# A change to a kernel

A Trainium2 kernel in raw Bass. Each change is traced through the code before it is run; then its result is given, and at the end why.

## The inputs

From the reference program:

~~~python
kernel_name = 'mk_seq_preln_d1_jaxref_r8_e69fda'
_drawn_inputs = setup_inputs
def setup_inputs(seed: int=0):
    np.random.seed(seed)
    _w = jnp.asarray
    def _L0_attn_setup():
        import jax, jax.numpy as jnp
        import numpy as np
        B, S, D_IN, D_OUT = (4, 256, 256, 256)
        key = jax.random.key(seed)
        k1, k2, k3, k4 = jax.random.split(key, 4)
        x = jax.random.normal(k1, (B, S, D_IN), dtype=jnp.float32)
        scale = 1.0 / np.sqrt(D_IN)
        Wq = jax.random.normal(k2, (D_IN, D_OUT), dtype=jnp.float32) * scale
        Wk = jax.random.normal(k3, (D_IN, D_OUT), dtype=jnp.float32) * scale
        Wv = jax.random.normal(k4, (D_IN, D_OUT), dtype=jnp.float32) * scale
        return {'x': x, 'Wq': Wq, 'Wk': Wk, 'Wv': Wv}
    _L0_attn_in = _L0_attn_setup()
    def _L0_ffn_setup():
        import jax, jax.numpy as jnp
        import numpy as np
        B, S, H = (4, 128, 256)
        E = 16
        K = 2
        I = 128
        N_SHARED = 2
        I_SHARED = I * N_SHARED
        RATIO = 0.1
        EPS = 1e-09
        def _swiglu(x, wg, wu, wd):
            return jax.nn.silu(x @ wg) * (x @ wu) @ wd
        key = jax.random.key(seed)
        ks = jax.random.split(key, 9)
        scale = 0.02
        x = jax.random.normal(ks[0], (B, S, H), dtype=jnp.float32)
        centroids = jax.random.normal(ks[1], (E, H), dtype=jnp.float32)
        gate_bias = jnp.zeros((E,), dtype=jnp.float32)
        wg_s = jax.random.normal(ks[2], (H, I_SHARED), dtype=jnp.float32) * scale
        wu_s = jax.random.normal(ks[3], (H, I_SHARED), dtype=jnp.float32) * scale
        wd_s = jax.random.normal(ks[4], (I_SHARED, H), dtype=jnp.float32) * scale
        wg = jax.random.normal(ks[5], (E, H, I), dtype=jnp.float32) * scale
        wu = jax.random.normal(ks[6], (E, H, I), dtype=jnp.float32) * scale
        wd = jax.random.normal(ks[7], (E, I, H), dtype=jnp.float32) * scale
        return {'x': x, 'centroids': centroids, 'gate_bias': gate_bias, 'wg_s': wg_s, 'wu_s': wu_s, 'wd_s': wd_s, 'wg': wg, 'wu': wu, 'wd': wd}
    _L0_ffn_in = _L0_ffn_setup()
    _d = {'L0_attn_x': _L0_attn_in['x'], 'L0_attn_Wq': _L0_attn_in['Wq'], 'L0_attn_Wk': _L0_attn_in['Wk'], 'L0_attn_Wv': _L0_attn_in['Wv'], 'L0_ffn_centroids': _L0_ffn_in['centroids'], 'L0_ffn_gate_bias': _L0_ffn_in['gate_bias'], 'L0_ffn_wg_s': _L0_ffn_in['wg_s'], 'L0_ffn_wu_s': _L0_ffn_in['wu_s'], 'L0_ffn_wd_s': _L0_ffn_in['wd_s'], 'L0_ffn_wg': _L0_ffn_in['wg'], 'L0_ffn_wu': _L0_ffn_in['wu'], 'L0_ffn_wd': _L0_ffn_in['wd']}
    _x0 = _d['L0_attn_x']
    _d['L0_attn_x'] = jax.random.normal(jax.random.fold_in(jax.random.key(seed), 1), (4, 512, 256), dtype=_x0.dtype)
    del _x0
    return _d
def setup_inputs(seed=0):
    import zlib
    import numpy as np
    out = dict(_drawn_inputs(seed))
    spreads = {'L0_ffn_gate_bias': (0.0, 0.8)}
    factors = {'L0_ffn_centroids': 8.0,
     'L0_ffn_wg_s': 8.0,
     'L0_ffn_wu_s': 8.0,
     'L0_ffn_wd_s': 8.0,
     'L0_ffn_wg': 6.837,
     'L0_ffn_wu': 6.769,
     'L0_ffn_wd': 6.769}
    for name, (base, spread) in spreads.items():
        noise = np.random.default_rng([zlib.crc32(name.encode()), seed]).standard_normal(out[name].shape)
        drawn = base * np.exp(spread * noise) if base else spread * noise
        out[name] = jnp.asarray(drawn.astype(out[name].dtype))
    for name, factor in factors.items():
        out[name] = (out[name] * factor).astype(out[name].dtype)
    return out
~~~

## The kernel

This version passes the check below. Parts that the changes do not touch are left out, as marked.

~~~python
from contextlib import ExitStack
import concourse.bass as bass
from concourse import mybir
P = 128
ALU = mybir.AluOpType
ACT = mybir.ActivationFunctionType
AX = mybir.AxisListType.X
F32 = mybir.dt.float32
F32R = mybir.dt.float32r
BF16 = mybir.dt.bfloat16
U32 = mybir.dt.uint32
I32 = mybir.dt.int32
LEAST_LOGIT = -87.0
LN_EPS = 1e-5
GATE_EPS = 1e-9
SHARED_RATIO = 0.1
MASKED = -1e30
RING = 8
ID_BITS = 4
IDS = 8
def block_causal_attention_and_moe(
    nc: bass.Bass, x, Wq, Wk, Wv, centroids, gate_bias, wg_s, wu_s, wd_s, wg, wu, wd, out
):
    B, S, D = x.shape
    E, _, I = wg.shape
    TILES = B * S // P
    BT = S // P
    KC = D // P
    HALVES = wg_s.shape[1] // I
    assert D == 256 and I == P and BT == 4 and E == 16 and HALVES == 2
    SCALE = float(D) ** -0.5
    EXPERT_TILES = 2 * TILES + E
    ROUTED = EXPERT_TILES - 1
    WORDS = EXPERT_TILES // IDS
    LIST_TILES = TILES + 1
    IDLE_TILES = EXPERT_TILES - 2 * TILES
    LIST_ROWS = LIST_TILES * P
    ROW = D + 2
    WE = KC * 2 * I + D
    CT = 2
    CHUNKS = TILES // CT
    RESULTS = 2 * TILES * P
    expert_rows = nc.dram_tensor("expert_rows", (E * LIST_ROWS + IDLE_TILES * P, ROW), F32, kind="Internal").ap()
    expert_out = nc.dram_tensor("expert_out", (RESULTS, D), F32, kind="Internal").ap()
    ctx = ExitStack()
    with ctx:
        def sb(name, shape, dt=F32):
            return ctx.enter_context(nc.sbuf_tensor(name, shape, dt))
        def sem(name):
            return ctx.enter_context(nc.semaphore(name))
        res = sb("res", [P, TILES, D])
        rows = sb("rows", [P, 2, BT, ROW])
        wv_raw = rows[:, 0].rearrange("p t r -> p (t r)")[:, 0:KC * D].rearrange("p (c n) -> p c n", c=KC)
        cen_raw = rows[:, 1].rearrange("p t r -> p (t r)")[0:E, 0:D]
        padding = rows[:, 0, BT - 1, :]
# ... lines 56 to 79 left out
        rsum = sb("rsum", [P, BT])
        rinv = sb("rinv", [P, BT])
        en = sb("en", [P, BT, E])
        logit = sb("logit", [P, BT, E])
        bias_all = sb("bias_all", [P, E])
        result_row = sb("result_row", [P, 2, BT], U32)
        iota_u = sb("iota_u", [P, EXPERT_TILES], I32)
        list_u = sb("list_u", [P, E], I32)
        ones_e = sb("ones_e", [P, E])
        weight = sb("weight", [P, 2, BT])
        list_at = sb("list_at", [P, E])
        aff = sb("aff", [P, BT, E])
        biased = sb("biased", [P, BT, E])
        top8 = sb("top8", [P, BT, 8])
        top8_at = sb("top8_at", [P, BT, 8], U32)
        top_at = sb("top_at", [P, 2, BT])
        iota_f = sb("iota_f", [P, EXPERT_TILES])
        hot = sb("hot", [P, 2, BT, E])
        picked = sb("picked", [P, 2, BT, E])
# ... lines 99 to 107 left out
        with ExitStack() as attention:
            def asb(name, shape, dt=F32):
                return attention.enter_context(nc.sbuf_tensor(name, shape, dt))
# ... lines 111 to 119 left out
            v_lo = asb("v_lo", [P, BT, D], F32R)
            pT_hi = asb("pT_hi", [P, 2, S], F32R)
            pT_lo = asb("pT_lo", [P, 2, S], F32R)
            x2T_hi, x2T_lo = pT_hi, pT_lo
            logit_T = xn[0:E, 0:2, :].rearrange("p t d -> p (t d)")
            hs_hi = asb("hs_hi", [P, HALVES, S], F32R)
            hs_lo = asb("hs_lo", [P, HALVES, S], F32R)
            hs = asb("hs", [P, HALVES, S])
            wqk_raw = probs[:].rearrange("p w (c n) -> p w c n", c=KC)
        template = sb("template", [P, ROW])
        cnt = sb("cnt", [P, E])
        cnt_i = sb("cnt_i", [P, E], I32)
        tiles_f = sb("tiles_f", [P, E])
        ends = sb("ends", [P, E])
        gap = sb("gap", [P, E])
        pad_at = sb("pad_at", [P, E], U32)
        past = sb("past", [1, EXPERT_TILES, E])
        skipped = sb("skipped", [1, EXPERT_TILES, E])
        tile_f = sb("tile_f", [1, EXPERT_TILES])
        tile_at = sb("tile_at", [1, EXPERT_TILES], U32)
        tile_expert = sb("tile_expert", [1, EXPERT_TILES])
        digit = sb("digit", [1, IDS])
        shifted = sb("shifted", [1, WORDS, IDS])
        half_f = sb("half_f", [1, 2, WORDS])
        half_u = sb("half_u", [1, 2, WORDS], U32)
        word = sb("word", [1, WORDS], U32)
        ring = sb("ring", [P, RING, ROW])
        dest = sb("dest", [P, RING], U32)
# ... lines 148 to 156 left out
        bank = ctx.enter_context(nc.psum_tensor("bank", [P, 8, 512], F32))
# ... lines 158 to 160 left out
        filled = sem("filled")
# ... lines 162 to 178 left out
        pe_o = sem("pe_o"); d_rinv = sem("d_rinv"); d_o = sem("d_o")
        pe_x2T = sem("pe_x2T"); a_x2T = sem("a_x2T"); d_x2T = sem("d_x2T")
        pe_logit_T = sem("pe_logit_T"); a_logit_T = sem("a_logit_T"); pe_logit = sem("pe_logit"); d_logit = sem("d_logit"); a_en = sem("a_en")
        r_step = sem("r_step")
        ROUTE_STEPS = 14
        sum_step = sem("sum_step")
        sum_done = sem("sum_done")
        hot_done = sem("hot_done"); ranks = sem("ranks"); ranks_read = sem("ranks_read")
        slots_done = sem("slots_done"); weights_done = sem("weights_done")
        pads_done = sem("pads_done"); template_made = sem("template_made"); padded = sem("padded"); tiles_done = sem("tiles_done"); words_done = sem("words_done")
        sent = sem("sent")
        pe_g = sem("pe_g"); pe_u = sem("pe_u"); a_gs = sem("a_gs"); d_hs = sem("d_hs")
        a_hs = sem("a_hs"); hs_split = sem("hs_split"); pe_down = sem("pe_down"); d_shared = sem("d_shared")
        ld_t = [sem(f"ld_t{k}") for k in range(RING)]
        pe_t = sem("pe_t"); a_t = sem("a_t"); d_t = sem("d_t"); d_dest = sem("d_dest")
        pe_gu = sem("pe_gu"); a_silu = sem("a_silu"); d_h = sem("d_h")
        pe_hT = sem("pe_hT"); a_hT = sem("a_hT"); d_hT = sem("d_hT")
        pe_y = sem("pe_y"); a_y = sem("a_y")
        sc_y = [sem(f"sc_y{k}") for k in range(RING)]
# ... lines 198 to 202 left out
        out_chunks = out.rearrange("b (n t p) d -> (b n) p t d", t=CT, p=P)
        def need(eng, s, v):
            if v > 0:
                eng.wait_ge(s, v)
        def over_batches(body):
            for b in range(B):
                body(b, first=b == 0, last=b == B - 1)
        def pipelined(stages):
            for lag, f in stages:
                for j in range(max(lag, 0)):
                    f(j)
            for j in range(ROUTED + 2):
                for lag, f in stages:
                    if 0 <= j + lag < ROUTED:
                        f(j + lag)
        def split3(pe, acc, hi, lo, rhi, rlo, first, last):
            pe.matmul(acc, lo, rhi, start=first, stop=False)
            pe.matmul(acc, hi, rlo, start=False, stop=False)
            return pe.matmul(acc, hi, rhi, start=False, stop=last)
        SP_LISTS = 9
        def pad_lists(eng, first, end):
            eng.wait_ge(template_made, 1)
            eng.wait_ge(pads_done, 1)
            for e in range(first, end):
                row = eng.value_load(pad_at[0:1, e:e + 1], min_val=0, max_val=E * LIST_ROWS - P)
                eng.dma_start(expert_rows[bass.ds(row, P), :], template[:]).then_inc(padded, 16)
        STAT_TILES = [range(0, BT), range(BT, TILES - BT), range(TILES - BT, TILES)]
        block = ctx.enter_context(nc.Block())
        @block.sync
        def _(sp):
            sp.dma_start(res[:, 0:BT, :], x_v[0]).then_inc(ld_x[0], 16)
            for n, w in enumerate((Wq, Wk)):
                sp.dma_start(wqk_raw[:, n], w.rearrange("(c p) n -> p c n", p=P)).then_inc(ld_wqk, 16)
            sp.dma_start(wv_raw, Wv.rearrange("(c p) n -> p c n", p=P)).then_inc(ld_wv, 16)
            sp.dma_start(cen_raw, centroids).then_inc(ld_cen, 16)
            for b in range(1, B):
                sp.dma_start(res[:, b * BT:(b + 1) * BT, :], x_v[b]).then_inc(ld_x[b], 16)
            def gate_up(k, half):
                return w_raw[:, k, 0:KC * 2 * I].rearrange("p (c n) -> p c n", c=KC)[:, :, half * I:(half + 1) * I]
            for k in range(HALVES):
                for half, w in enumerate((wg_s, wu_s)):
                    sp.dma_start(gate_up(k, half), w[:, k * I:(k + 1) * I].rearrange("(c p) i -> p c i", p=P)).then_inc(ld_w[k], 16)
                sp.dma_start(w_raw[:, k, KC * 2 * I:WE], wd_s[k * I:(k + 1) * I, :]).then_inc(ld_w[k], 16)
            sp.dma_start(bias_all[:], gate_bias.rearrange("(a e) -> a e", a=1).broadcast_to([P, E])).then_inc(ld_bias, 16)
            sp.wait_ge(consts, 1)
            sp.dma_start(expert_rows[E * LIST_ROWS:, :].rearrange("(j p) r -> p j r", p=P),
                         padding.unsqueeze(1).broadcast_to([P, IDLE_TILES, ROW])).then_inc(filled, 16)
            for e in range(E):
                k = e % 2
                sp.wait_ge(w_lo_done, e + HALVES - 1)
                for half, w in enumerate((wg, wu)):
                    sp.dma_start(gate_up(k, half), w[e].rearrange("(c p) i -> p c i", p=P)).then_inc(ld_w[k], 16)
                sp.dma_start(w_raw[:, k, KC * 2 * I:WE], wd[e]).then_inc(ld_w[k], 16)
            pad_lists(sp, 0, SP_LISTS)
            def first_row(j):
                return sp.value_load(tile_at[0:1, j:j + 1], min_val=0, max_val=E * LIST_ROWS + IDLE_TILES * P - P)
            def load_tile(j, row):
                sp.dma_start(ring[:, j % RING, :], expert_rows[bass.ds(row, P), :]).then_inc(ld_t[j % RING], 16)
            sp.wait_ge(tiles_done, 1)
            first_rows = [first_row(j) for j in range(RING)]
            sp.wait_ge(filled, 16)
            sp.wait_ge(padded, 16 * E)
            sp.wait_ge(sent, 16 * 2 * TILES)
            for j in range(RING):
                load_tile(j, first_rows[j])
            for j in range(RING, ROUTED):
                row = first_row(j)
                sp.wait_ge(d_dest, 2 * (j - RING + 1))
                sp.wait_ge(pe_t, j - RING + 1)
                load_tile(j, row)
            for k in range(RING):
                sp.wait_ge(sc_y[k], 16 * len(range(k, ROUTED, RING)))
            for n in range(CHUNKS):
                if n >= 4:
                    sp.wait_ge(f_done, n - 3)
                sp.dma_start(both[:, n % 4], both_v[n]).then_inc(ld_both[n % 4], 16)
            sp.wait_ge(stored, 16 * CHUNKS)
        @block.gpsimd
        def _(pool):
            g = nc.gpsimd
            done = [0]
            def step(ins):
                done[0] += 1
                ins.then_inc(c_step, 1)
                pool.wait_ge(c_step, done[0])
            def make_padding(rows_):
                step(g.memset(rows_, 0.0))
                step(g.iota(rows_[:, D:D + 1].bitcast(U32), pattern=[[0, 1]], base=RESULTS, channel_multiplier=1))
# ... lines 291 to 293 left out
            step(g.memset(minus_half[:], -0.5))
            step(g.memset(mask_b[:], 0.0))
            step(g.affine_select(out=mask_b[:], in_=mask_b[:], compare_op=ALU.is_ge, fill=MASKED, base=0,
                                 pattern=[[-1, P]], channel_multiplier=1))
            step(g.memset(before_b[:], 1.0))
            step(g.affine_select(out=before_b[:], in_=before_b[:], compare_op=ALU.is_gt, fill=0.0, base=0,
                                 pattern=[[1, P]], channel_multiplier=-1))
            step(g.memset(ones_b[:], 1.0))
            make_padding(padding)
            step(g.iota(result_row[:], pattern=[[1, 2], [2 * P, BT]], base=0, channel_multiplier=2))
            step(g.iota(iota_u[:], pattern=[[1, EXPERT_TILES]], base=0, channel_multiplier=0))
            step(g.iota(list_u[:], pattern=[[LIST_ROWS, E]], base=0, channel_multiplier=0))
            step(g.tensor_copy(list_at[:], list_u[:]))
            step(g.tensor_copy(iota_f[:], iota_u[:]))
            step(g.memset(hot_sum[:], 0.0))
            step(g.memset(hot_b[:, BT, :], 0.0))
            step(g.tensor_copy(ident_b[:], ident[:]))
            g.memset(ones_e[:], 1.0).then_inc(consts, 1)
            def rsqrt(nth, tiles, mean_var, plus_eps, rs, mv_ready, added, ready):
                n = tiles.stop - tiles.start
                pool.wait_ge(mv_ready, nth + 1)
                g.tensor_scalar(plus_eps[:, tiles], mean_var[:, tiles, 1], LN_EPS, None, ALU.add).then_inc(added, 1)
                pool.wait_ge(added, nth + 1)
                g.tensor_tensor(rs[:, tiles], plus_eps[:, tiles], minus_half[:, 0:n], ALU.pow).then_inc(ready, 1)
            def weights_lo(s, e, k):
                pool.wait_ge(w_hi_done, s + 1)
                g.tensor_tensor(w_lo[:, e, :], w_raw[:, k, :], w_hi[:, e, :].bitcast(F32),
                                ALU.subtract).then_inc(w_lo_done, 1)
            def shared_lo(b):
                for half in range(HALVES):
                    pool.wait_ge(a_hs, HALVES * b + half + 1)
                    g.tensor_tensor(hs_lo[:, half, :], hs[:, half, :], hs_hi[:, half, :].bitcast(F32),
                                    ALU.subtract).then_inc(hs_split, 1)
            def name_rows(b):
                pool.wait_ge(filled, 16)
                pool.wait_ge(weights_done, b + 1)
                g.tensor_copy(rows[:, :, :, D].bitcast(U32), result_row[:]).then_inc(rows_named, 1)
                g.tensor_copy(rows[:, :, :, D + 1], weight[:]).then_inc(rows_named, 1)
                pool.wait_ge(rows_named, 3 * b + 2)
                g.tensor_scalar(result_row[:], result_row[:], float(2 * BT * P), None, ALU.add).then_inc(rows_named, 1)
            def send_rows(b):
                pool.wait_ge(rows_named, 3 * b + 3)
                pool.wait_ge(rows_copied, 2 * (b + 1))
                pool.wait_ge(slots_done, b + 1)
                for c in range(2):
                    for t in range(BT):
                        g.indirect_dma_start(expert_rows, bass.IndirectOffsetOnAxis(slot_u[:, c, t:t + 1], 0),
                                             rows[:, c, t, :], None).then_inc(sent, 16)
            def free_rows(b):
                pool.wait_ge(sent, 16 * 2 * BT * (b + 1))
                pool.sem_inc(rows_free, 1)
            pool.sem_inc(rows_free, 1)
# ... lines 346 to 357 left out
                rsqrt(b, slice(0, BT), mv2, veps2, rstd2, ln2_mv, ln2_ve, ln2_rstd)
                if last:
                    send_rows(b - 1)
                weights_lo(HALVES + BT * b + BT - 1, BT * b + BT - 1, (BT - 1) % 2)
                if not first and not last:
                    send_rows(b - 1)
                if not first:
                    free_rows(b - 1)
            over_batches(batch)
            pool.wait_ge(pe_logit, B)
            step(g.memset(template[:], 0.0))
            g.iota(template[:, D:D + 1].bitcast(U32), pattern=[[0, 1]], base=RESULTS, channel_multiplier=1).then_inc(template_made, 1)
            name_rows(B - 1)
            send_rows(B - 1)
            for j in range(ROUTED):
                k = j % RING
                pool.wait_ge(a_y, j + 1)
                g.indirect_dma_start(expert_out, bass.IndirectOffsetOnAxis(dest[:, k:k + 1], 0),
                                     y_sb[:, k, :], None, bounds_check=RESULTS - 1, oob_is_err=False).then_inc(sc_y[k], 16)
        @block.scalar
        def _(act):
            a = nc.scalar
            def weights_hi(s, e, k, nth):
                act.wait_ge(ld_w[k], 48 * (nth + 1))
                a.activation(w_hi[:, e, :], w_raw[:, k, :], ACT.Copy).then_inc(w_hi_done, 1)
            def transposed(b, made, mine, hi, at, freed, freed_at, chunks=range(KC)):
                need(act, freed, freed_at)
                for c in chunks:
                    act.wait_ge(made, KC * b + c + 1)
                    a.activation(hi[:, c, :], bank[:, at + c, :], ACT.Copy).then_inc(mine, 1)
            def copy_logits(b, at=4):
                act.wait_ge(pe_logit_T, b + 1)
                a.activation(logit_T, bank[0:E, at, :], ACT.Copy).then_inc(a_logit_T, 1)
            def gates(b):
                act.wait_ge(d_logit, b + 1)
                a.activation(en[:], logit[:], ACT.Exp, scale=-1.0).then_inc(a_en, 1)
            def copy_rows(b):
                act.wait_ge(filled, 16)
                act.wait_ge(rows_free, b + 1)
                act.wait_ge(ln2_done, BT * (b + 1))
                for c in range(2):
                    a.activation(rows[:, c, :, 0:D], x2[:], ACT.Copy).then_inc(rows_copied, 1)
            def shared_silu(b):
                for half in range(HALVES):
                    act.wait_ge(pe_g, HALVES * b + half + 1)
                    a.activation(hs[:, half, :], bank[:, half, :], ACT.Silu).then_inc(a_gs, 1)
            def shared_hi(b):
                for half in range(HALVES):
                    act.wait_ge(d_hs, HALVES * b + half + 1)
                    a.activation(hs_hi[:, half, :], hs[:, half, :], ACT.Copy).then_inc(a_hs, 1)
            def batch(b, first, last):
                need(act, pe_o, BT * b)
                for n in range(2):
                    act.wait_ge(pe_v, 2 * b + n + 1)
                    a.activation(v_hi[:, 2 * n:2 * n + 2, :].rearrange("p t d -> p (t d)"), bank[:, n, :],
                                 ACT.Copy).then_inc(a_v, 1)
                for m in range(KC):
                    act.wait_ge(pe_qT, KC * b + m + 1)
                    a.activation(qT_hi[:, m, :], bank[:, 2 + m, :], ACT.Copy).then_inc(a_qT, 1)
                if not first:
                    transposed(b - 1, pe_x2T, a_x2T, x2T_hi, 4, pe_o, BT * b)
                def exps(n):
                    i, cols = BT - 1 - n, (BT - n) * P
                    act.wait_ge(d_nbias, BT * b + n + 1)
                    need(act, pe_pT, BT * b + max(n - 1, 0))
                    a.activation(probs[:, n % 2, 0:cols], bank[:, 6 + n % 2, 0:cols], ACT.Exp, bias=nbias[:, i:i + 1],
                                 scale=SCALE, accum_out=rsum[:, i:i + 1]).then_inc(a_exp, 1)
                def probsT(n):
                    cols = (BT - n) * P
                    act.wait_ge(pe_pT, BT * b + n + 1)
                    need(act, pe_o, BT * b + max(n - 1, 0))
                    a.activation(pT_hi[:, n % 2, 0:cols], bank[:, n % 2, 0:cols], ACT.Copy).then_inc(a_pT, 1)
# ... lines 430 to 454 left out
                weights_hi(HALVES + BT * b + 3, BT * b + 3, 1, 2 * b + 2)
            act.wait_ge(ld_wv, 16)
            a.activation(wv_hi[:], wv_raw, ACT.Copy).then_inc(wv_done, 1)
            for n in range(2):
                act.wait_ge(wT_done, n + 1)
                a.activation(wqkT[:, n].rearrange("p c n -> p (c n)"), bank[:, n, :], ACT.Copy).then_inc(wT_copied, 1)
            transposed(0, pe_xT, a_xT, xT_hi, 6, None, 0)
            act.wait_ge(a_done, 1)
            a.activation(a_hi[:].rearrange("p c n -> p (c n)"), bank[:, 2, :], ACT.Copy).then_inc(a_hi_done, 1)
            act.wait_ge(cenT, 1)
            a.activation(cen_hi[:], bank[:, 3, 0:KC * E].rearrange("p (c e) -> p c e", c=KC),
                         ACT.Copy).then_inc(cen_hi_done, 1)
            for n in range(HALVES):
                weights_hi(n, E + n, n, 0)
            over_batches(batch)
            transposed(B - 1, pe_x2T, a_x2T, x2T_hi, 6, pe_o, BT * B)
            copy_logits(B - 1, 2)
            gates(B - 1)
            shared_silu(B - 1)
            copy_rows(B - 1)
            shared_hi(B - 1)
            pad_lists(act, SP_LISTS, E)
            def tile_hi(j):
                act.wait_ge(pe_t, j + 1)
                a.activation(gT_hi[:, j % 4, :], bank[:, j % 2, 0:D], ACT.Copy).then_inc(a_t, 1)
            def silu(j):
                act.wait_ge(pe_gu, j + 1)
                a.activation(sg[:, j % 2, :], bank[:, 2 + j % 2, 0:I], ACT.Silu).then_inc(a_silu, 1)
            def hidden_hi(j):
                act.wait_ge(pe_hT, j + 1)
                a.activation(hT_hi[:, j % 2, :], bank[:, 4 + j % 2, 0:P], ACT.Copy).then_inc(a_hT, 1)
            def keep_results(j):
                k = j % RING
                act.wait_ge(pe_y, j + 1)
                need(act, sc_y[k], 16 * (j // RING))
                a.activation(y_sb[:, k, :], bank[:, 6 + j % 2, 0:D], ACT.Copy, scale=gate[:, k:k + 1]).then_inc(a_y, 1)
            pipelined([(2, tile_hi), (0, silu), (-1, hidden_hi), (-2, keep_results)])
            for n in range(CHUNKS):
                act.wait_ge(f_done, n + 1)
                act.dma_start(out_chunks[n], res[:, n * CT:(n + 1) * CT, :]).then_inc(stored, 16)
        @block.vector
        def _(dve):
            v = nc.vector
            def res_tile(b, t):
                return res[:, BT * b + t, :]
            def stats_of_inputs(tiles):
                for t in tiles:
                    v.bn_stats(stats1[:, t, :], res[:, t, :]).then_inc(ln1_stats, 1)
                dve.wait_ge(ln1_stats, tiles[-1] + 1)
                for t in tiles:
                    ins = v.bn_aggr(mv1[:, t, :], stats1[:, t, :])
                ins.then_inc(ln1_mv, 1)
            def normalized_input(b):
                dve.wait_ge(ln1_rstd, 1 if b == 0 else len(STAT_TILES))
                need(dve, pe_xT, KC * b)
                for t in range(BT):
                    at = BT * b + t
                    v.tensor_scalar(xn[:, t, :], res_tile(b, t), mv1[:, at:at + 1, 0], rstd1[:, at:at + 1],
                                    ALU.subtract, ALU.mult).then_inc(ln1_done, 1)
            def batch_stats(b):
                dve.wait_ge(ln2_stats, BT * (b + 1))
                for t in range(BT):
                    ins = v.bn_aggr(mv2[:, t, :], stats2[:, t, :])
                ins.then_inc(ln2_mv, 1)
            def normalized(b):
                dve.wait_ge(ln2_rstd, b + 1)
                for t in range(BT):
                    v.tensor_scalar(x2[:, t, :], res_tile(b, t), mv2[:, t, 0:1], rstd2[:, t:t + 1],
                                    ALU.subtract, ALU.mult).then_inc(ln2_done, 1)
            def sub(dst, src, hi):
                return v.tensor_tensor(dst, src, hi.bitcast(F32), ALU.subtract)
            def transposed(b, his, mine, lo, hi, at, freed, freed_at, chunks=range(KC)):
                need(dve, freed, freed_at)
                for c in chunks:
                    dve.wait_ge(his, KC * b + c + 1)
                    sub(lo[:, c, :], bank[:, at + c, :], hi[:, c, :]).then_inc(mine, 1)
# ... lines 531 to 546 left out
            def step(ins):
                n_step[0] += 1
                ins.then_inc(r_step, 1)
                dve.wait_ge(r_step, step_base[0] + n_step[0])
            step_base = [0]
            def over_e(ap):
                return ap.unsqueeze(3).broadcast_to([P, 2, BT, E])
            def both_experts(ap):
                return ap.unsqueeze(1).broadcast_to([P, 2, BT, E])
            def choose(b):
# ... lines 557 to 573 left out
            def take_ranks(b, at=5):
                dve.wait_ge(ranks, b + 1)
                v.tensor_tensor(pos[:], bank[:, at, 0:BT * E].rearrange("p (t e) -> p t e", t=BT),
                                list_at[:].unsqueeze(1).broadcast_to([P, BT, E]), ALU.add).then_inc(ranks_read, 1)
            def weigh(b):
                step(v.tensor_tensor(picked[:], hot[:], both_experts(aff[:]), ALU.mult))
                step(v.tensor_reduce(taff[:], picked[:], AX, ALU.add))
                step(v.tensor_tensor(tsum[:], taff[:, 0], taff[:, 1], ALU.add))
                step(v.tensor_scalar(tsum[:], tsum[:], GATE_EPS, None, ALU.add))
                step(v.reciprocal(tsum[:], tsum[:]))
                need(dve, rows_named, 3 * b)
                v.tensor_tensor(weight[:], taff[:], tsum[:].unsqueeze(1).broadcast_to([P, 2, BT]), ALU.mult).then_inc(weights_done, 1)
            def place(b):
                dve.wait_ge(ranks_read, b + 1)
                step(v.tensor_tensor(picked[:], hot[:], both_experts(pos[:]), ALU.mult))
                step(v.tensor_reduce(slot_f[:], picked[:], AX, ALU.add))
                dve.wait_ge(rows_free, b + 1)
                v.tensor_copy(slot_u[:], slot_f[:]).then_inc(slots_done, 1)
                assert n_step[0] == ROUTE_STEPS
            def count_in(b):
                v.tensor_reduce(in_batch[:], hot_b[:, 0:BT].rearrange("p t e -> p e t"), AX, ALU.add).then_inc(sum_step, 1)
                dve.wait_ge(sum_step, b + 1)
                v.tensor_tensor(hot_sum[:], hot_sum[:], in_batch[:], ALU.add).then_inc(sum_done, 1)
            def shared_hidden(b, *halves):
                for half in halves:
                    dve.wait_ge(a_gs, HALVES * b + half + 1)
                    dve.wait_ge(pe_u, HALVES * b + half + 1)
                    v.tensor_tensor(hs[:, half, :], hs[:, half, :], bank[:, 4 + half, :], ALU.mult).then_inc(d_hs, 1)
            def add_shared(b):
                for n in range(2):
                    dve.wait_ge(pe_down, 2 * b + n + 1)
                    r = res[:, BT * b + 2 * n:BT * b + 2 * n + 2, :].rearrange("p t d -> p (t d)")
                    v.scalar_tensor_tensor(out=r, in0=bank[:, 4 + n, :], scalar=SHARED_RATIO, in1=r,
                                           op0=ALU.mult, op1=ALU.add).then_inc(d_shared, 1)
            def clamped(b, at=5):
                dve.wait_ge(pe_logit, b + 1)
                v.tensor_scalar(logit[:], bank[:, at, 0:BT * E].rearrange("p (t e) -> p t e", t=BT),
                                LEAST_LOGIT, None, ALU.max).then_inc(d_logit, 1)
            def batch(b, first, last):
                need(dve, pe_o, BT * b)
# ... lines 614 to 624 left out
                def row_max(n):
                    i = BT - 1 - n
                    dve.wait_ge(pe_s, BT * b + n + 1)
                    v.reduce_max(smax[:, i:i + 1], bank[:, 6 + n % 2, 0:(i + 1) * P], AX).then_inc(d_max, 1)
                    dve.wait_ge(d_max, BT * b + n + 1)
                    v.tensor_scalar(nbias[:, i:i + 1], smax[:, i:i + 1], -SCALE, None, ALU.mult).then_inc(d_nbias, 1)
                def probsT(n):
                    cols = (BT - n) * P
                    dve.wait_ge(a_pT, BT * b + n + 1)
                    need(dve, pe_o, BT * b + max(n - 1, 0))
                    sub(pT_lo[:, n % 2, 0:cols], bank[:, n % 2, 0:cols], pT_hi[:, n % 2, 0:cols]).then_inc(d_pT, 1)
                def attended(n):
                    i = BT - 1 - n
                    dve.wait_ge(a_exp, BT * b + n + 1)
                    v.reciprocal(rinv[:, i:i + 1], rsum[:, i:i + 1]).then_inc(d_rinv, 1)
                    dve.wait_ge(d_rinv, BT * b + n + 1)
                    dve.wait_ge(pe_o, BT * b + n + 1)
                    r = res_tile(b, i)
                    v.scalar_tensor_tensor(out=r, in0=bank[:, 2 + n % 2, 0:D], scalar=rinv[:, i:i + 1], in1=r,
                                           op0=ALU.mult, op1=ALU.add).then_inc(d_o, 1)
                def attended_stats(n):
                    dve.wait_ge(d_o, BT * b + n + 1)
                    v.bn_stats(stats2[:, BT - 1 - n, :], res_tile(b, BT - 1 - n)).then_inc(ln2_stats, 1)
# ... lines 648 to 689 left out
            normalized(B - 1)
            transposed(B - 1, a_x2T, d_x2T, x2T_lo, x2T_hi, 6, pe_o, BT * B)
            add_shared(B - 2)
            clamped(B - 1, 3)
            choose(B - 1)
            weigh(B - 1)
            take_ranks(B - 1, 3)
            place(B - 1)
            count = bank[:, 3, BT * E:(BT + 1) * E]
            v.tensor_tensor(pad_at[:], count, list_at[:], ALU.add).then_inc(pads_done, 1)
            v.tensor_scalar(cnt[:], count, float(P - 1), None, ALU.add).then_inc(ranks_read, 1)
            shared_hidden(B - 1, *range(HALVES))
            for half in range(HALVES):
                dve.wait_ge(a_hs, HALVES * (B - 1) + half + 1)
                sub(hs_lo[:, half, :], hs[:, half, :], hs_hi[:, half, :]).then_inc(hs_split, 1)
            step_base[0], n_step[0] = ROUTE_STEPS * B, 0
            dve.wait_ge(ranks_read, B + 1)
            dve.wait_ge(hs_split, HALVES * B)
            step(v.tensor_copy(cnt_i[:], cnt[:]))
            step(v.tensor_scalar(cnt_i[:], cnt_i[:], P.bit_length() - 1, None, ALU.arith_shift_right))
            step(v.tensor_copy(tiles_f[:], cnt_i[:]))
            step(v.tensor_tensor_scan(ends[:], ones_e[:], tiles_f[:], 0.0, ALU.mult, ALU.add))
            step(v.tensor_scalar(gap[:], tiles_f[:], -1.0, float(LIST_TILES), ALU.mult, ALU.add))
            step(v.tensor_tensor(past[:], ends[0:1, :].unsqueeze(1).broadcast_to([1, EXPERT_TILES, E]),
                                 iota_f[0:1, :].unsqueeze(2).broadcast_to([1, EXPERT_TILES, E]), ALU.is_le))
            step(v.tensor_tensor(skipped[:], past[:], gap[0:1, :].unsqueeze(1).broadcast_to([1, EXPERT_TILES, E]), ALU.mult))
            step(v.tensor_reduce(tile_f[:], skipped[:], AX, ALU.add))
            step(v.tensor_tensor(tile_f[:], tile_f[:], iota_f[0:1, :], ALU.add))
            step(v.tensor_scalar(tile_f[:], tile_f[:], float(P), None, ALU.mult))
            v.tensor_copy(tile_at[:], tile_f[:]).then_inc(tiles_done, 1)
            step(v.tensor_reduce(tile_expert[:], past[:], AX, ALU.add))
            step(v.tensor_scalar(tile_expert[:], tile_expert[:], float(E - 1), None, ALU.min))
            for k in range(IDS):
                ins = v.memset(digit[:, k:k + 1], float(1 << (ID_BITS * (k % (IDS // 2)))))
            step(ins)
            step(v.tensor_tensor(shifted[:], tile_expert[:].rearrange("a (g k) -> a g k", k=IDS),
                                 digit[:].unsqueeze(1).broadcast_to([1, WORDS, IDS]), ALU.mult))
            for n in range(2):
                ins = v.tensor_reduce(half_f[:, n], shifted[:, :, n * IDS // 2:(n + 1) * IDS // 2], AX, ALU.add)
            step(ins)
            step(v.tensor_copy(half_u[:], half_f[:]))
            step(v.tensor_scalar(half_u[:, 1], half_u[:, 1], ID_BITS * IDS // 2, None, ALU.logical_shift_left))
            v.tensor_tensor(word[:], half_u[:, 0], half_u[:, 1], ALU.bitwise_or).then_inc(words_done, 1)
            add_shared(B - 1)
            def tile_lo_and_gate(j):
                k = j % RING
                dve.wait_ge(a_t, j + 1)
                sub(gT_lo[:, j % 4, :], bank[:, j % 2, 0:D], gT_hi[:, j % 4, :]).then_inc(d_t, 1)
                need(dve, sc_y[k], 16 * (j // RING))
                v.tensor_copy(dest[:, k:k + 1], ring[:, k, D:D + 1].bitcast(U32)).then_inc(d_dest, 1)
                v.tensor_copy(gate[:, k:k + 1], ring[:, k, D + 1:D + 2]).then_inc(d_dest, 1)
            def hidden(j):
                dve.wait_ge(a_silu, j + 1)
                v.tensor_tensor(h[:, j % 2, :], sg[:, j % 2, :], bank[:, 2 + j % 2, I:2 * I], ALU.mult).then_inc(d_h, 1)
            def hidden_lo(j):
                dve.wait_ge(a_hT, j + 1)
                sub(hT_lo[:, j % 2, :], bank[:, 4 + j % 2, 0:P], hT_hi[:, j % 2, :]).then_inc(d_hT, 1)
            pipelined([(2, tile_lo_and_gate), (0, hidden), (-1, hidden_lo)])
            for n in range(CHUNKS):
                r = res[:, n * CT:(n + 1) * CT, :]
                dve.wait_ge(ld_both[n % 4], 16 * (n // 4 + 1))
                v.tensor_tensor(r, r, both[:, n % 4, :, 0, :], ALU.add).then_inc(f_part, 1)
                dve.wait_ge(f_part, n + 1)
                v.tensor_tensor(r, r, both[:, n % 4, :, 1, :], ALU.add).then_inc(f_done, 1)
        @block.tensor
        def _(pe):
            def transpose_rows(src, c, to, made):
                for t in range(BT):
                    ins = pe.transpose(bank[:, to, t * P:(t + 1) * P], src[:, t, c * P:(c + 1) * P], ident[:])
                ins.then_inc(made, 1)
# ... lines 760 to 781 left out
            def logits_T(b, to=4):
                pe.wait_ge(d_x2T, KC * (b + 1))
                for c in range(KC):
                    ins = split3(pe, bank[0:E, to, :], cen_hi[:, c, :], cen_lo[:, c, :], x2T_hi[:, c, :], x2T_lo[:, c, :],
                                 c == 0, c == KC - 1)
                ins.then_inc(pe_logit_T, 1)
            def logits(b, to=5):
                pe.wait_ge(a_logit_T, b + 1)
                for t in range(BT):
                    ins = pe.transpose(bank[:, to, t * E:(t + 1) * E], logit_T[:, t * P:(t + 1) * P], ident[0:E, 0:E])
                ins.then_inc(pe_logit, 1)
            def shared_in(b, part, to, made, halves=range(HALVES), chunks=range(KC)):
                for half in halves:
                    for c in chunks:
                        at = slice((2 * c + part) * I, (2 * c + part + 1) * I)
                        ins = split3(pe, bank[:, to + half, :], w_hi[:, E + half, at], w_lo[:, E + half, at],
                                     x2T_hi[:, c, :], x2T_lo[:, c, :], c == 0, c == KC - 1)
                    if chunks[-1] == KC - 1:
                        ins.then_inc(made, 1)
            def shared_down(b, tiles=range(BT)):
                pe.wait_ge(hs_split, HALVES * (b + 1))
                at = slice(KC * 2 * I, WE)
                for t in tiles:
                    if t == 2:
                        pe.wait_ge(ranks_read, b + 1)
                    for half in range(HALVES):
                        own = slice(t * P, (t + 1) * P)
# ... lines 809 to 812 left out
            def rank(b, ranked, of_bank):
# ... lines 814 to 820 left out
                pe.matmul(ranked.rearrange("p (t e) -> p t e", e=E), ones_b[:],
                          hot_sum[:].unsqueeze(1).broadcast_to([P, BT + 1, E]), start=False, stop=True).then_inc(ranks, 1)
            def batch(b, first, last):
                pe.wait_ge(d_xT, KC * (b + 1))
# ... lines 825 to 856 left out
                def probsT(n):
                    pe.wait_ge(a_exp, BT * b + n + 1)
                    if n > 1:
                        pe.wait_ge(d_pT, BT * b + n - 1)
                    for kb in range(BT - n):
                        at = slice(kb * P, (kb + 1) * P)
                        ins = pe.transpose(bank[:, n % 2, at], probs[:, n % 2, at], ident[:])
                    ins.then_inc(pe_pT, 1)
# ... lines 865 to 923 left out
            def transpose_tile(j):
                k = j % RING
                pe.wait_ge(ld_t[k], 16 * (j // RING + 1))
                for c in range(KC):
                    ins = pe.transpose(bank[:, j % 2, c * P:(c + 1) * P], ring[:, k, c * P:(c + 1) * P], ident[:])
                ins.then_inc(pe_t, 1)
            words, experts = {}, {}
            def take_word(n):
                words[n] = pe.value_load(word[0:1, n:n + 1])
            def take_expert(j):
                experts[j] = pe.snap((words[j // IDS] >> (ID_BITS * (j % IDS))) & (E - 1), min_val=0, max_val=E - 1)
            def weights_of(j, at):
                return w_hi[:, bass.ds(experts[j], 1), at], w_lo[:, bass.ds(experts[j], 1), at]
            def await_tile(j):
                pe.wait_ge(d_t, j + 1)
            def routed_gate_up(j):
                for c in range(KC):
                    at = slice(c * P, (c + 1) * P)
                    rhi, rlo = weights_of(j, slice(c * 2 * I, (c + 1) * 2 * I))
                    ins = split3(pe, bank[:, 2 + j % 2, 0:2 * I], gT_hi[:, j % 4, at], gT_lo[:, j % 4, at], rhi, rlo,
                                 c == 0, c == KC - 1)
                    if c == 0 and j + 1 < ROUTED:
                        take_expert(j + 1)
                ins.then_inc(pe_gu, 1)
            def await_hidden(j):
                pe.wait_ge(d_hT, j + 1)
            def hidden_T(j):
                pe.wait_ge(d_h, j + 1)
                pe.transpose(bank[:, 4 + j % 2, 0:P], h[:, j % 2, :], ident[:]).then_inc(pe_hT, 1)
            def routed_down(j):
                rhi, rlo = weights_of(j, slice(KC * 2 * I, WE))
                split3(pe, bank[:, 6 + j % 2, 0:D], hT_hi[:, j % 2, :], hT_lo[:, j % 2, :], rhi, rlo, True, True)\
                    .then_inc(pe_y, 1)
                del experts[j]
# ... lines 958 to 966 left out
_INS = ['L0_attn_x', 'L0_attn_Wq', 'L0_attn_Wk', 'L0_attn_Wv', 'L0_ffn_centroids', 'L0_ffn_gate_bias', 'L0_ffn_wg_s',
        'L0_ffn_wu_s', 'L0_ffn_wd_s', 'L0_ffn_wg', 'L0_ffn_wu', 'L0_ffn_wd']
_OUTS = [((4, 512, 256), 'float32')]
def kernel(**inputs):
# ... lines 971 to 976 left out
    for name in _INS:
        a = _np.ascontiguousarray(inputs[name])
        arrays[f"in_{name}_dram"] = a
        args.append(nc.dram_tensor(f"in_{name}_dram", a.shape, _mybir.dt.from_np(a.dtype), kind="ExternalInput").ap())
    for i, (shape, dtype) in enumerate(_OUTS):
        dt = _mybir.dt.from_np(_np.dtype(dtype))
        args.append(nc.dram_tensor(f"out_{i}_dram", shape, dt, kind="ExternalOutput").ap())
# ... lines 984 to 988 left out
~~~

## The check

Each version is built for the chip and then run in the instruction-level simulator with its race detector on. The run must end, and the outputs must be finite and agree with the reference within bounds. A version can fail by a data race, a semaphore race, a deadlock, NaN or inf, wrong values, a read of memory that it has not written, or a refusal by the build. The simulator fills memory that was never written with NaN and refuses most reads of bytes that still belong to an earlier tile.

## Change 1, to the kernel above

~~~diff
--- before.py
+++ after.py
@@ -33,14 +33,13 @@
     ROUTED = EXPERT_TILES - 1
     WORDS = EXPERT_TILES // IDS
     LIST_TILES = TILES + 1
-    IDLE_TILES = EXPERT_TILES - 2 * TILES
     LIST_ROWS = LIST_TILES * P
     ROW = D + 2
     WE = KC * 2 * I + D
     CT = 2
     CHUNKS = TILES // CT
     RESULTS = 2 * TILES * P
-    expert_rows = nc.dram_tensor("expert_rows", (E * LIST_ROWS + IDLE_TILES * P, ROW), F32, kind="Internal").ap()
+    expert_rows = nc.dram_tensor("expert_rows", (E * LIST_ROWS, ROW), F32, kind="Internal").ap()
     expert_out = nc.dram_tensor("expert_out", (RESULTS, D), F32, kind="Internal").ap()
     ctx = ExitStack()
     with ctx:
@@ -126,13 +125,15 @@
             hs_lo = asb("hs_lo", [P, HALVES, S], F32R)
             hs = asb("hs", [P, HALVES, S])
             wqk_raw = probs[:].rearrange("p w (c n) -> p w c n", c=KC)
-        template = sb("template", [P, ROW])
         cnt = sb("cnt", [P, E])
         cnt_i = sb("cnt_i", [P, E], I32)
         tiles_f = sb("tiles_f", [P, E])
         ends = sb("ends", [P, E])
         gap = sb("gap", [P, E])
-        pad_at = sb("pad_at", [P, E], U32)
+        list_end = sb("list_end", [P, E])
+        end_step = sb("end_step", [1, E])
+        reached = sb("reached", [1, EXPERT_TILES, E])
+        tile_end = sb("tile_end", [1, EXPERT_TILES])
         past = sb("past", [1, EXPERT_TILES, E])
         skipped = sb("skipped", [1, EXPERT_TILES, E])
         tile_f = sb("tile_f", [1, EXPERT_TILES])
@@ -185,7 +186,7 @@
         sum_done = sem("sum_done")
         hot_done = sem("hot_done"); ranks = sem("ranks"); ranks_read = sem("ranks_read")
         slots_done = sem("slots_done"); weights_done = sem("weights_done")
-        pads_done = sem("pads_done"); template_made = sem("template_made"); padded = sem("padded"); tiles_done = sem("tiles_done"); words_done = sem("words_done")
+        tiles_done = sem("tiles_done"); words_done = sem("words_done")
         sent = sem("sent")
         pe_g = sem("pe_g"); pe_u = sem("pe_u"); a_gs = sem("a_gs"); d_hs = sem("d_hs")
         a_hs = sem("a_hs"); hs_split = sem("hs_split"); pe_down = sem("pe_down"); d_shared = sem("d_shared")
@@ -219,13 +220,6 @@
             pe.matmul(acc, lo, rhi, start=first, stop=False)
             pe.matmul(acc, hi, rlo, start=False, stop=False)
             return pe.matmul(acc, hi, rhi, start=False, stop=last)
-        SP_LISTS = 9
-        def pad_lists(eng, first, end):
-            eng.wait_ge(template_made, 1)
-            eng.wait_ge(pads_done, 1)
-            for e in range(first, end):
-                row = eng.value_load(pad_at[0:1, e:e + 1], min_val=0, max_val=E * LIST_ROWS - P)
-                eng.dma_start(expert_rows[bass.ds(row, P), :], template[:]).then_inc(padded, 16)
         STAT_TILES = [range(0, BT), range(BT, TILES - BT), range(TILES - BT, TILES)]
         block = ctx.enter_context(nc.Block())
         @block.sync
@@ -245,23 +239,21 @@
                 sp.dma_start(w_raw[:, k, KC * 2 * I:WE], wd_s[k * I:(k + 1) * I, :]).then_inc(ld_w[k], 16)
             sp.dma_start(bias_all[:], gate_bias.rearrange("(a e) -> a e", a=1).broadcast_to([P, E])).then_inc(ld_bias, 16)
             sp.wait_ge(consts, 1)
-            sp.dma_start(expert_rows[E * LIST_ROWS:, :].rearrange("(j p) r -> p j r", p=P),
-                         padding.unsqueeze(1).broadcast_to([P, IDLE_TILES, ROW])).then_inc(filled, 16)
+            sp.dma_start(expert_rows.rearrange("(e l p) r -> l p e r", e=E, p=P)[0],
+                         padding.unsqueeze(1).broadcast_to([P, E, ROW])).then_inc(filled, 16)
             for e in range(E):
                 k = e % 2
                 sp.wait_ge(w_lo_done, e + HALVES - 1)
                 for half, w in enumerate((wg, wu)):
                     sp.dma_start(gate_up(k, half), w[e].rearrange("(c p) i -> p c i", p=P)).then_inc(ld_w[k], 16)
                 sp.dma_start(w_raw[:, k, KC * 2 * I:WE], wd[e]).then_inc(ld_w[k], 16)
-            pad_lists(sp, 0, SP_LISTS)
             def first_row(j):
-                return sp.value_load(tile_at[0:1, j:j + 1], min_val=0, max_val=E * LIST_ROWS + IDLE_TILES * P - P)
+                return sp.value_load(tile_at[0:1, j:j + 1], min_val=0, max_val=E * LIST_ROWS - P)
             def load_tile(j, row):
                 sp.dma_start(ring[:, j % RING, :], expert_rows[bass.ds(row, P), :]).then_inc(ld_t[j % RING], 16)
             sp.wait_ge(tiles_done, 1)
             first_rows = [first_row(j) for j in range(RING)]
             sp.wait_ge(filled, 16)
-            sp.wait_ge(padded, 16 * E)
             sp.wait_ge(sent, 16 * 2 * TILES)
             for j in range(RING):
                 load_tile(j, first_rows[j])
@@ -302,7 +294,7 @@
             make_padding(padding)
             step(g.iota(result_row[:], pattern=[[1, 2], [2 * P, BT]], base=0, channel_multiplier=2))
             step(g.iota(iota_u[:], pattern=[[1, EXPERT_TILES]], base=0, channel_multiplier=0))
-            step(g.iota(list_u[:], pattern=[[LIST_ROWS, E]], base=0, channel_multiplier=0))
+            step(g.iota(list_u[:], pattern=[[LIST_ROWS, E]], base=P, channel_multiplier=0))
             step(g.tensor_copy(list_at[:], list_u[:]))
             step(g.tensor_copy(iota_f[:], iota_u[:]))
             step(g.memset(hot_sum[:], 0.0))
@@ -364,9 +356,6 @@
                 if not first:
                     free_rows(b - 1)
             over_batches(batch)
-            pool.wait_ge(pe_logit, B)
-            step(g.memset(template[:], 0.0))
-            g.iota(template[:, D:D + 1].bitcast(U32), pattern=[[0, 1]], base=RESULTS, channel_multiplier=1).then_inc(template_made, 1)
             name_rows(B - 1)
             send_rows(B - 1)
             for j in range(ROUTED):
@@ -473,7 +462,6 @@
             shared_silu(B - 1)
             copy_rows(B - 1)
             shared_hi(B - 1)
-            pad_lists(act, SP_LISTS, E)
             def tile_hi(j):
                 act.wait_ge(pe_t, j + 1)
                 a.activation(gT_hi[:, j % 4, :], bank[:, j % 2, 0:D], ACT.Copy).then_inc(a_t, 1)
@@ -696,14 +684,14 @@
             take_ranks(B - 1, 3)
             place(B - 1)
             count = bank[:, 3, BT * E:(BT + 1) * E]
-            v.tensor_tensor(pad_at[:], count, list_at[:], ALU.add).then_inc(pads_done, 1)
+            v.tensor_tensor(list_end[:], count, list_at[:], ALU.add).then_inc(ranks_read, 1)
             v.tensor_scalar(cnt[:], count, float(P - 1), None, ALU.add).then_inc(ranks_read, 1)
             shared_hidden(B - 1, *range(HALVES))
             for half in range(HALVES):
                 dve.wait_ge(a_hs, HALVES * (B - 1) + half + 1)
                 sub(hs_lo[:, half, :], hs[:, half, :], hs_hi[:, half, :]).then_inc(hs_split, 1)
             step_base[0], n_step[0] = ROUTE_STEPS * B, 0
-            dve.wait_ge(ranks_read, B + 1)
+            dve.wait_ge(ranks_read, B + 2)
             dve.wait_ge(hs_split, HALVES * B)
             step(v.tensor_copy(cnt_i[:], cnt[:]))
             step(v.tensor_scalar(cnt_i[:], cnt_i[:], P.bit_length() - 1, None, ALU.arith_shift_right))
@@ -715,8 +703,14 @@
             step(v.tensor_tensor(skipped[:], past[:], gap[0:1, :].unsqueeze(1).broadcast_to([1, EXPERT_TILES, E]), ALU.mult))
             step(v.tensor_reduce(tile_f[:], skipped[:], AX, ALU.add))
             step(v.tensor_tensor(tile_f[:], tile_f[:], iota_f[0:1, :], ALU.add))
-            step(v.tensor_scalar(tile_f[:], tile_f[:], float(P), None, ALU.mult))
-            v.tensor_copy(tile_at[:], tile_f[:]).then_inc(tiles_done, 1)
+            v.tensor_tensor(end_step[:, 0:E - 1], list_end[0:1, 1:E], list_end[0:1, 0:E - 1], ALU.subtract)
+            step(v.tensor_scalar(end_step[:, E - 1:E], list_end[0:1, E - 1:E], -1.0, None, ALU.mult))
+            step(v.tensor_tensor(reached[:], past[:], end_step[:].unsqueeze(1).broadcast_to([1, EXPERT_TILES, E]), ALU.mult))
+            v.tensor_scalar(tile_f[:], tile_f[:], float(P), float(P), ALU.mult, ALU.add)
+            step(v.tensor_reduce(tile_end[:], reached[:], AX, ALU.add))
+            step(v.tensor_scalar(tile_end[:], tile_end[:], list_end[0:1, 0:1], -float(P), ALU.add, ALU.add))
+            step(v.tensor_tensor(tile_f[:], tile_f[:], tile_end[:], ALU.min))
+            v.tensor_scalar(tile_at[:], tile_f[:], 0.0, None, ALU.max).then_inc(tiles_done, 1)
             step(v.tensor_reduce(tile_expert[:], past[:], AX, ALU.add))
             step(v.tensor_scalar(tile_expert[:], tile_expert[:], float(E - 1), None, ALU.min))
             for k in range(IDS):
~~~

### Trace

1. The diff, in order.
- `expert_rows` shrinks to `E * LIST_ROWS` rows, and `IDLE_TILES` goes.
- SBUF loses `template` and `pad_at`. It gains `list_end`, `end_step`, `reached` and `tile_end`.
- Semaphores `pads_done`, `template_made` and `padded` go, with `pad_lists` and its calls on SP and ACT.
- The `filled` DMA now writes the first 128 rows of each of the 16 lists.
- `first_row` has a smaller `max_val`.
- `list_u` gets `base=P`.
- Pool loses the template memset and iota and the wait on `pe_logit`.
- DVE writes `list_end` with a `ranks_read` increment, and the later wait becomes `B + 2`.
- `tile_at` is computed by a new chain.

2. Constants: TILES=16, EXPERT_TILES=48, ROUTED=47, LIST_TILES=17, LIST_ROWS=2176, E*LIST_ROWS=34816, RESULTS=4096, ROW=258. List e now holds padding at rows 2176e..2176e+127 and its entries from 2176e+128. Can a list overflow? The 2048 tokens choose an expert at most once each, so the last entry is 2176e+128+2047 = 2176e+2175. It fits exactly, and the last list ends at 34815.

3. Fill DMA: `expert_rows.rearrange("(e l p) r -> l p e r", e=E, p=P)[0]` is [128, 16, 258], and the source is `padding.unsqueeze(1).broadcast_to([P, E, ROW])`, the same shape. Partition is the source's dim 0. The source repeats and the destination names each element once. `padding` is finished before `consts`, which SP awaits. Overwriting it waits: both `copy_rows` and `name_rows` have `wait_ge(filled, 16)`. Padding carries destination 4096+p and gate 0.

4. Does the new chain give the right row? `past[j, e]` is 1 when `ends[e] <= j`. Take counts 200, 0, 300: tiles 2, 0, 3; ends 2, 2, 5; list_end 328, 2304, 4780.
- j=0: tile_f = 0, times 128 plus 128 gives 128; tile_end = 328-128 = 200; min is 128. Rows 128..255.
- j=1: 256 against 200 gives 200. Rows 200..327, the last 128 entries.
- j=2: two lists are past. The gap sum is 15+17=32, so tile_f = 34, giving 4480. tile_end = 328+(2304-328)+(4780-2304)-128 = 4652. Min is 4480 = 2*2176+128, correct.
- j=4: 4736 against 4652 gives 4652, rows 4652..4779.
A list with count 50 starts at base+50: 78 padding rows, then 50 entries. All rows read are filled or sent.

5. Idle tiles: all lists are past, so the `end_step` sum is list_end[15]-list_end[0]-list_end[15]. With list_end[0] that is 0, then -128. Min gives -128, and `ALU.max` with 0.0 gives 0. They load rows 0..127, padding of list 0. Their destinations exceed `bounds_check=RESULTS - 1` and are dropped. The largest start is at most 34816-128, equal to the new `max_val`. All values are integers far below 2^24, so exact.

6. Same-engine order in the chain. The Trainium skill page on VectorE warns that DRAIN does not make a read after write safe. The first `end_step` operation has no step, but the next one increments and DVE waits for it; ScalarE/VectorE queues are strict FIFO. `tile_f` times P plus P has no step, but two steps follow before `ALU.min` reads it. `reached` is stepped before the reduce, and `tile_end` before each next use. The `tile_at` write carries `tiles_done`, and SP loads after waiting on it.

7. `ranks_read`: four increments by `take_ranks`, then `list_end` makes 5 and `cnt` makes 6. `dve.wait_ge(ranks_read, B + 2)` waits for 6, so both are complete. Does a PE wait pass early? `pe.wait_ge(ranks_read, b + 1)` needs at most 4 in the printed `shared_down`, and all increments come from DVE in order. Bank 3 is next written by printed code in `routed_gate_up` for j=1, which needs an expert from `word`, whose final write follows the `B + 2` wait on DVE.

8. Operands: `list_end` reads one PSUM and one SBUF tensor. `end_step` reads two slices starting at partition 0. The `tile_end` scalar is a [1,1] fp32 pointer. Writing U32 from fp32 arithmetic is an ordinary conversion. Each is legal.

9. Overlay: these buffers are allocated after `attention` closes, so their addresses move. `cnt` moves down 1056 bytes to the start of the region, formerly under `template`, whose write awaited `pe_logit` at B. The early DVE writes are `cnt` (bytes 0..63) and `list_end` (320..383). They come after `clamped(B - 1, 3)`, which awaits `pe_logit` at 4, so the old condition is kept. The other scratch is written after `hs_split` at 8. `ring` starts 2232 bytes higher: minus the removed buffers, plus 3328. It spans about 10.8 to 19.0 KB; `v_lo`, `pT_hi`, `pT_lo` then `hs_hi` follow unseen buffers. The order and sizes of lines 111 to 119 are left out, so the exact neighbour is not settled. Space growth is small and the total cannot be formed.

10. Removed waits: `padded` protected only tail rows, now unused. ACT and SP lose `template_made` and `pads_done` together with their producers. Pool's `name_rows(B - 1)` still has `weights_done` and `filled`; `free_rows(b - 1)` has already waited for the previous batch's sends. `sent` at 512 still precedes the tile loads.

11. Repeated entries. In step 4, tiles 0 and 1 both hold rows 200..255. Both scatter them by `g.indirect_dma_start(expert_out, ...)` to the same 56 result rows. Between the scatters Pool awaits only `a_y`, not `sc_y` of the previous tile. The Trainium skill's DMA page says two DMAs on one queue are not ordered in their writes. Are the values equal? The expert, input row and gate are identical and matmul rows are independent, so each duplicate writes the same value. SP awaits every `sc_y` before reading `expert_out`, so the final value does not depend on order. Within one scatter no real destination repeats, since a list names each result once.

12. Can this be reported as a race? By addresses, it is an unordered write pair, present whenever a count exceeds 128 and is not a multiple of 128; the average is 256. If indirect targets are followed by their actual rows across DMAs, B results. If whole-tensor targets were compared strictly, the earlier kernel's successive scatters into `expert_out` would already collide, and so would its pads against `sent` rows. So the check either follows exact rows or does not compare these indirect writes. The printed lines do not say which.

13. Weighing: addresses, counts, ordering and reads all close, and the numerical result is unaffected by duplicates. The riskiest new access is the duplicate scatter, closed for values by the `sc_y` waits before `both` is loaded, but not ordered pairwise. The forecast is a pass, with a data race on `expert_out` as the main alternative.

Verdict before the run: it passes the check (chance of passing: 62 in 100).

### Result

The version failed with a data race.

~~~text
RaceCondition: Single-core race (core 0)
WRITE(expert_out) without proper synchronization with prior op WRITE(expert_out) that updates sc_y4 to 16, but this WRITE only waited on sc_y4 >= 0. Both are SDMA packets (numbered per (queue, engine) ring, over the whole run, in the order their producers registered them): prior is packet #36 on SWDGE queue 0 (qPoolDynamic) engine 5; current is packet #37 on SWDGE queue 0 (qPoolDynamic) engine 0: different SDMA engines of one queue, and nothing but a waited semaphore orders packets across engines. Remedy: wait the earlier DMA's semaphore before issuing the later one, or keep every packet of on [cut]
Prior Instruction I-1170 :  PL DMACopy out=[dt.float32@expert_out_set:[[256, 4096], [1, 256]]] in=[dt.float32@y_sb_set+1024:[[2048, 128], [1, 256]], dt.uint32@dest_set+4:[[8, 128], [1, 1]], R[Pool_val_4095_1168]] queue=qPoolDynamic mode=Copy oob_is_err=False cce_op=AluOpType.bypass single_packet=False ant_dge_precooked=False  update:S[sc_y4]+=16
Current Instruction I-1174 :  PL DMACopy out=[dt.float32@expert_out_set:[[256, 4096], [1, 256]]] in=[dt.float32@y_sb_set+1280:[[2048, 128], [1, 256]], dt.uint32@dest_set+5:[[8, 128], [1, 1]], R[Pool_val_4095_1172]] queue=qPoolDynamic mode=Copy oob_is_err=False cce_op=AluOpType.bypass single_packet=False ant_dge_precooked=False  update:S[sc_y5]+=16
~~~

## Trying a fix

Steps 11 and 12 named this unordered pair. The prior scatter, tile 4, updates `sc_y4`; the current one, tile 5, waited for zero. SWDGE engines 5 and 0 give no order. Only neighbouring tiles of one list share rows, so awaiting the previous scatter orders every such pair.

~~~diff
--- before.py
+++ after.py
@@ -362,4 +362,5 @@
                 k = j % RING
                 pool.wait_ge(a_y, j + 1)
+                need(pool, sc_y[(j - 1) % RING], 16 * ((j - 1) // RING + 1))
                 g.indirect_dma_start(expert_out, bass.IndirectOffsetOnAxis(dest[:, k:k + 1], 0),
                                      y_sb[:, k, :], None, bounds_check=RESULTS - 1, oob_is_err=False).then_inc(sc_y[k], 16)
~~~

Each scatter now starts after tile `j - 1` has landed in full, so both writes of a shared row are ordered. At `j` = 0 the count is 0 and `need` emits nothing; at 8 it is 16 on `sc_y[7]`, at 9 it is 32 on `sc_y[0]`. The next increment of the awaited semaphore is issued later by Pool, so no semaphore race or deadlock follows. The remaining risk is a later overlay fault in moved buffers that the early stop hid. Chance of passing: 88 in 100.

The patched version passed the check.

The run bears out the cause and the patch, which was not run on a chip. The try's "Only neighbouring tiles of one list share rows" is too narrow: every idle tile loads rows 0..127, but those destinations are dropped. The wait cures the race and adds more order than needed: scatters of different lists no longer overlap either. The overlapping last tile stays. Another mend would be to give the repeated rows a destination above `RESULTS - 1` where `dest` is written, so that `bounds_check` drops them.

## Why change 1 failed

The forecast was wrong. The deciding rule is in the message and in the Trainium skill's DMA page: sharing a queue does not order a later DMA's write after an earlier DMA's write; a wait on the earlier one's completion semaphore before the later one is issued does. The original kernel had the same scatter loop; there each real result row occurred in one tile only.

On a chip harm is unlikely (not run): both plain 1024-byte writes carry the same row's result, and SP waits for every `sc_y` before reading.

The trace in hindsight. Step 11 found the very pair of writes but closed it with "the final value does not depend on order". That is true of the values, but it does not order the two writes. The check's wording, "A version can fail by a data race", names no such exemption.

Step 12 then left open whether indirect targets are compared, and step 13 ranked the pass first. The missing order could be read before the run: in the failing version the needs on `sc_y[k]` in ACT and DVE reach back RING tiles, not one. The patched version supplies the wait that reaches back one.

Step 9 also miscounts: `list_end`, `end_step`, `reached` and `tile_end` add 64+64+3072+192=3392 bytes, so `ring` rises 2272 bytes, not 2232. Its quoted range of about 10.8 to 19.0 KB still agrees with the corrected shift.

To carry over. When a change lets two DMAs write the same bytes, as tiles that overlap in their input rows do here, follow the destinations into each DMA and look for a wait on the first one's completion before the second is issued. Equal values do not excuse the pair before a race detector.
